# A change to a kernel

A Trainium2 kernel in raw Bass. Each change is traced through the code before it is run; then its result is given, and at the end why.

## The inputs

The reference program's inputs, by name, type and shape:

~~~text
x: float32 [32, 64, 512]
ctx_1024: float32 [32, 64, 128]
mask_SxS2_ff0: float32 [64, 64]
L0_attn_Wq_d: float32 [512, 12]
L0_attn_bq_d: float32 [12]
L0_attn_W_qk: float32 [12, 128]
L0_attn_b_qk: float32 [128]
L0_attn_Wkv_d: float32 [512, 4]
L0_attn_bkv_d: float32 [4]
L0_attn_Wv_u: float32 [4, 512]
L0_attn_bv_u: float32 [512]
L0_attn_Wo: float32 [512, 512]
L0_attn_bo: float32 [512]
L0_ffn_W_up: float32 [512, 512]
L0_ffn_gate_w: float32 [4, 512]
L0_ffn_expert_bias: float32 [4]
L0_ffn_lora_A: float32 [4, 8, 512]
L0_ffn_lora_B: float32 [4, 512, 8]
L1_attn_up_w: float32 [128, 512]
L1_attn_gate_w: float32 [128, 512]
L1_attn_local_point: float32 [128]
L1_attn_local_approx_output: float32 [512, 128]
L1_attn_fuse_weight: float32 [512, 128, 6]
L1_attn_discount_factor: float32 [6]
L1_attn_ffn_gate_w: float32 [1248, 512]
L1_attn_ffn_up_w: float32 [1248, 512]
L1_attn_ffn_down_w: float32 [512, 1248]
L1_xattn_Wq: float32 [64, 64]
L1_xattn_Wk: float32 [64, 64]
L1_xattn_Wv: float32 [64, 64]
L1_xattn_Wskip: float32 [64, 64]
L1_ffn_gate_w: float32 [512, 8]
L1_ffn_up_w: float32 [512, 1024]
L1_ffn_down_w: float32 [1024, 512]
L1_ffn_fc1_w: float32 [512, 256]
L1_ffn_fc2_w: float32 [256, 512]
L1_ffn_expert_w: float32 [256, 256]
L1_ffn_ln_gamma: float32 [512]
L1_ffn_ln_beta: float32 [512]
~~~

## The kernel

This version passes the check below. Parts that the changes do not touch are left out, as marked.

~~~python
import math
from contextlib import ExitStack
import concourse.bass as bass
from concourse import mybir
F32 = mybir.dt.float32
F16 = mybir.dt.float16
BF16 = mybir.dt.bfloat16
ALU = mybir.AluOpType
ACT = mybir.ActivationFunctionType
AX = mybir.AxisListType
NSEQ, S, D = 32, 64, 512
TOK = NSEQ * S
NT = TOK // 128
KB = D // 128
NC = 4
TC = NT // NC
CH = 128 * TC
EPS = 1e-5
H = 32
DL = 4
QL = 12
DH = D // H
G8 = 8
XS = 2.0 ** 8
WS = 2.0 ** 8
HS = 2.0 ** 2
FS = 2.0 ** 4
# ... lines 28 to 34 stand in the diff
SD, G6 = 128, 6
FD = 1248
FB = [(i, min(128, FD - i)) for i in range(0, FD, 128)]
# ... lines 38 to 43 stand in the diff
FW = KB * FC + FU * D
NP_D, NP_C, NP_F = 16, 4, 8
PD, PC, PF = DW // NP_D, CW // NP_C, FW // NP_F
assert PD * NP_D == DW and PC * NP_C == CW and PF * NP_F == FW
# ... lines 48 to 51 left out
def wait_apart(eng, sem, value, marks):
    eng.wait_ge(sem, value)
    eng.sem_inc(marks, 1)
# ... lines 55 to 59 left out
        last = nc.tensor.transpose(ps[:, 128 * k:128 * k + 128], xn[:, 128 * k:128 * k + 128], held.ident[:])
    return last
def mm3(nc, ps, st, mv, start, stop):
    nc.tensor.matmul(ps, st[0], mv[0], start=start, stop=False)
    nc.tensor.matmul(ps, st[0], mv[1], start=False, stop=False)
    return nc.tensor.matmul(ps, st[1], mv[0], start=False, stop=stop)
# ... lines 66 to 69 left out
def split_piece(nc, pool, raw, hi, lo, loaded, loaded_at, done, done_at, marks):
    wait_apart(pool, loaded, loaded_at, marks)
    nc.gpsimd.tensor_scalar(raw, raw, WS, None, ALU.mult).then_inc(done, 1)
    wait_apart(pool, done, done_at + 1, marks)
    nc.gpsimd.tensor_copy(hi, raw).then_inc(done, 1)
    wait_apart(pool, done, done_at + 2, marks)
    nc.gpsimd.tensor_tensor(lo, raw, hi, ALU.subtract).then_inc(done, 1)
def setup_stage(nc, held, a):
    with ExitStack() as es:
        def sb(name, shape, dt=F32):
            return es.enter_context(nc.sbuf_tensor(name, shape, dt))
        def sem(name):
            held.used_up.append(nc.alloc_semaphore(name))
            return held.used_up[-1]
        def pb(name, shape):
            return es.enter_context(nc.psum_tensor(name, shape, F32))
# ... lines 86 to 135 left out
        with nc.Block() as block:
            @block.sync
            def _(sp):
# ... lines 139 to 150 left out
            def _(pool):
# ... lines 152 to 177 left out
            def _(v):
                made = 0
                def step(ins):
                    nonlocal made
                    made += 1
                    ins.then_inc(cast, 1)
                nc.vector.memset(kq_raw[:], 0.0).then_inc(kq_clear, 1)
                step(nc.vector.memset(held.wkq[:, :, 96 + 2 * QL:97 + 2 * QL], 0.0))
# ... lines 186 to 191 stand in the diff
                step(nc.vector.tensor_tensor(held.sel_low[:], held.sel_low[:], sel_q[:], ALU.add))
                step(nc.vector.tensor_scalar(not_q[:], sel_q[:], -1.0, 1.0, ALU.mult, ALU.add))
                step(nc.vector.tensor_scalar(held.mask_bs[:], held.mask_b[:], AS, None, ALU.mult))
                step(nc.vector.tensor_reduce(held.onehot[:], sel_o[:], AX.X, ALU.max))
                for e in range(EX4):
                    step(nc.vector.memset(held.rank[:, e:e + 1], float(EX4 - e)))
# ... lines 198 to 206 left out
                nc.vector.tensor_tensor(growth[:, 1:G6], disc[:, 1:G6], disc[:, 0:G6 - 1],
                                        ALU.subtract).then_inc(growth_ready, 1)
# ... lines 209 to 299 left out
def update_tile(v, nc, held, c, i, ready, x_sum, scale, read, marks, credit=1):
# ... lines 301 to 306 left out
    apart, stats = marks
# ... lines 308 to 315 left out
class Weights:
    def __init__(self, nc, held, es, name, dram, hi, lo, pieces, width):
        self.nc, self.held, self.dram, self.hi, self.lo, self.pieces, self.width = nc, held, dram, hi, lo, pieces, width
        self.raw = es.enter_context(nc.sbuf_tensor(name + "_raw", [128, 2, width], F32))
        self.loaded = [held.sems.enter_context(nc.semaphore(f"{name}_loaded_{j}")) for j in range(2)]
        self.split = held.sems.enter_context(nc.semaphore(name + "_split"))
    def fetch(self, sp):
        width = self.width
        with sp.Fori(0, self.pieces // 2) as q:
            for j in range(2):
                sp.wait_ge(self.split, 6 * q + 3 * j + 3)
                sp.dma_start(self.raw[:, j, :],
                             self.dram[:, bass.ds((2 * q + j) * width, width)]).then_inc(self.loaded[j], 16)
    def divide(self, pool):
        nc, width = self.nc, self.width
        pool.sem_inc(self.split, 6)
        with pool.Fori(0, self.pieces // 2) as q:
            for j in range(2):
                part = bass.ds((2 * q + j) * width, width)
                split_piece(nc, pool, self.raw[:, j, :], self.hi[:, part], self.lo[:, part], self.loaded[j],
                            16 * q + 16, self.split, 6 * q + 3 * j + 6, self.held.apart)
        pool.wait_ge(self.split, 3 * self.pieces + 6)
NU = 2 * TC
UH = H // 2
def soft_unit(nc, v, sems, bufs, u, slot, credit=0):
    s_ready, top_ready, t_ready, sub_ready = sems
    p_s, top, prob = bufs
# ... lines 343 to 363 left out
def high_pt(nc, act, sems, pt, p_t, u, slot, credit=0):
# ... lines 365 to 370 left out
def low_pt(nc, v, pt_high, pt_ready, pt, p_t, u, slot):
    for b in range(2):
        v.wait_ge(pt_high, 2 * u + b + 1)
        nc.vector.scalar_tensor_tensor(pt[1][:, slot, b, :], p_t[:, b, :], PS, pt[0][:, slot, b, :],
                                       ALU.mult, ALU.subtract).then_inc(pt_ready, 1)
def stage_a(nc, held, a):
    with ExitStack() as es:
        def sb(name, shape, dt=F32):
            return es.enter_context(nc.sbuf_tensor("a_" + name, shape, dt))
        def sem(name):
            held.used_up.append(nc.alloc_semaphore("a_" + name))
            return held.used_up[-1]
        def pb(name, shape):
            return es.enter_context(nc.psum_tensor("a_" + name, shape, F32))
        PR = 96
        KQ = 97 + 2 * QL
        N = NC * 2 * TC
        bd = held.bd
        xn = sb("xn", [128, 2, D])
        xt = sb("xt", [128, KB, CH])
        kf = sb("kf", [128, CH])
        kh = sb("kh", [128, CH], F16)
# ... lines 393 to 405 stand in the diff
        p_m = pb("p_m", [128, D])
        p_f = pb("p_f", [128, 2, D])
# ... lines 408 to 421 stand in the diff
            return [(kind, c - 1 if kind in "ZO" else c + 1, i) for kind, i in ring[j]
                    if (c > 0 if kind in "ZO" else c + 1 < NC)]
        uses = [(kind, 0, i) for kind, i in first]
        for n in range(N):
            uses += chunk_uses(n // 8, n % 8)
        uses += [(kind, NC - 1, i) for kind, i in final]
        bank_of = {use: u % 2 for u, use in enumerate(uses)}
        bank_user = {use: uses[u - 2] for u, use in enumerate(uses) if u >= 2}
        def bank(use):
            return p_f[:, bank_of[use], :]
        rs_at = held.rs_steps = held.rs_steps + 2
# ... lines 433 to 442 stand in the diff
                for w in vb:
                    nc.gpsimd.memset(w[:], 0.0).then_inc(vb_clear, 1)
# ... lines 445 to 472 stand in the diff
                def norm(c, i):
                    if TC * c + i >= 2:
                        v.wait_ge(tr_ready, TC * c + i - 1)
                    norm_tile(nc, held, xn[:, i % 2, :], TC * c + i).then_inc(xn_ready, 1)
                def make_keys(c):
                    v.wait_ge(kf_ready, c + 1)
                    if c:
                        v.wait_ge(q_ready, 4 * c)
                    nc.vector.tensor_copy(kh[0:KQ, :], kf[0:KQ, :]).then_inc(kh_ready, 1)
                    v.wait_ge(kh_ready, c + 1)
                    nc.vector.scalar_tensor_tensor(keys[0:KQ, :], kh[0:KQ, :], held.sel_low[0:KQ, 0:1], kf[0:KQ, :],
                                                   ALU.mult, ALU.subtract).then_inc(keys_ready, 1)
                def spread(c, heads):
                    v.wait_ge(keys_ready, c + 1)
                    if c >= 2:
                        v.wait_ge(st_ready, 2 * TC * (c - 1))
                    for h in heads:
                        nc.vector.tensor_scalar(bd[0:PR, c % 2, :, h, :],
                                                keys[0:PR, :].rearrange("p (b k) -> p b k", k=S),
                                                held.mask_a[:, h:h + 1], None, ALU.mult).then_inc(bd_ready, 1)
                def values(c):
# ... lines 494 to 506 left out
                def low_query(c, g):
                    r = slice(64, 96)
                    v.wait_ge(q_high, 4 * c + g + 1)
                    nc.vector.scalar_tensor_tensor(qs[r, c % 2, g, :], bank(("Q", c, g))[r], 1.0 / WS,
                                                   qs[r, c % 2, g, :], ALU.mult, ALU.subtract).then_inc(q_low, 1)
# ... lines 512 to 517 left out
                def norm_z(t):
# ... lines 519 to 522 left out
                    if c:
                        v.wait_ge(zt_ready, c)
                    v.wait_ge(rec_ready, t + 1)
                    nc.vector.tensor_tensor(z[:, i, :, :, :], sums[:, :, :, 0:DL],
                                            rec[:].rearrange("p s (h a) -> p s h a", a=1)
                                            .broadcast_to([128, 2, UH, DL]), ALU.mult).then_inc(z_ready, 1)
                def low_z(c):
                    v.wait_ge(zt_high, c + 1)
                    nc.vector.scalar_tensor_tensor(zt[1][:], bank(("Z", c, 0)), AS, zt[0][:], ALU.mult,
                                                   ALU.subtract).then_inc(zt_low, 1)
                def update(c, i):
                    t = TC * c + i
# ... lines 535 to 578 stand in the diff
                spread(0, range(8))
                values(0)
                for g in range(4):
                    low_query(0, g)
                peak(0)
# ... lines 584 to 599 stand in the diff
                def copy_x(c, i):
                    act.wait_ge(tr_ready, TC * c + i + 1)
                    if c:
                        act.wait_ge(lat_ready, c)
                    nc.scalar.activation(xt[:, :, 128 * i:128 * i + 128],
                                         bank(("T", c, i)).rearrange("p (k n) -> p k n", k=KB),
# ... lines 606 to 624 left out
                def front(use):
                    kind, c, i = use
# ... lines 627 to 634 left out
                def shift(n):
                    c, i, slot = n // 8, n % 8 // 2, n % 2
# ... lines 637 to 666 left out
            def _(pe):
# ... lines 668 to 685 left out
                    transpose_tile(nc, held, bank(("T", c, i)), xn[:, i % 2, :]).then_inc(tr_ready, 1)
# ... lines 687 to 689 left out
                        last = nc.tensor.matmul(bank(("L", c, 0))[0:KQ], held.wkq[:, k, :], xt[:, k, :],
                                                start=k == 0, stop=k == KB - 1)
                    last.then_inc(lat_ready, 1)
                def values(c):
                    pe.wait_ge(kf_ready, c + 1)
                    for b in range(2 * TC):
                        for h in range(2):
                            last = nc.tensor.matmul(bank(("V", c, 0))[64 * h:64 * h + 64, DL * b:DL * b + DL],
                                                    kf[0:DL, 64 * b:64 * b + 64], held.ident[0:DL, 0:DL],
                                                    start=True, stop=True)
                    last.then_inc(vt_ready, 1)
# ... lines 701 to 703 left out
                        last = nc.tensor.matmul(bank(("Q", c, g))[0:PR],
                                                w[96:KQ, g, :, :].rearrange("p a n -> p (a n)"), keys[96:KQ, :],
                                                start=w is held.wqk[0], stop=w is held.wqk[1])
                    last.then_inc(q_ready, 1)
                def turn_z(c):
                    pe.wait_ge(z_ready, TC * c + TC)
                    for i in range(TC):
                        for s in range(2):
                            for g in range(2):
                                r = slice(64 * g, 64 * g + 64)
                                at = 128 * i + 64 * s
                                last = nc.tensor.matmul(bank(("Z", c, 0))[r, at:at + 64],
                                                        z[r, i, s, :, :].rearrange("p h d -> p (h d)"),
                                                        held.ident[r, r], start=True, stop=True)
# ... lines 718 to 722 left out
                    nc.tensor.matmul(bank(("O", c, i)), held.units[:], held.bvo[:], start=False,
                                     stop=True).then_inc(o_ready, 1)
                def front(use):
                    kind, c, i = use
# ... lines 727 to 739 left out
                def scores(n):
                    c, i, slot = n // 8, n % 8 // 2, n % 2
                    pe.wait_ge(bd_ready, 8 * c + 8)
                    pe.wait_ge(q_low, 4 * c + 2 * slot + 2)
                    if n:
                        pe.wait_ge(top_ready, n)
                    for gi in range(2):
                        for s in range(2):
                            at = 128 * i + 64 * s
                            last = nc.tensor.matmul(p_s[64 * s:64 * s + 64, gi, :],
                                                    qs[0:PR, c % 2, 2 * slot + gi, at:at + 64],
# ... lines 751 to 753 left out
                def turn_top(n):
                    pe.wait_ge(top_ready, n + 1)
                    if n:
# ... lines 757 to 763 stand in the diff
                    pe.wait_ge(mx_ready, n + 1)
                    if n:
                        pe.wait_ge(exp_ready, n)
                    for s in range(2):
                        at = 128 * i + 64 * s
# ... lines 769 to 775 left out
                def attend(n):
                    c, i, slot = n // 8, n % 8 // 2, n % 2
                    pe.wait_ge(pt_ready, n + 1)
                    pe.wait_ge(vb_ready, 2 * c + 2)
                    if slot == 0 and n:
                        pe.wait_ge(z_ready, n // 2)
                    for s in range(2):
                        for hp in range(4):
                            at = (DL + 1) * (UH * s + 8 * slot + 2 * hp)
# ... lines 785 to 806 left out
def stage_b(nc, held, a):
    with ExitStack() as es:
        def sb(name, shape, dt=F32):
            return es.enter_context(nc.sbuf_tensor("b_" + name, shape, dt))
        def sem(name):
            return held.sems.enter_context(nc.semaphore("b_" + name))
        def pb(name, shape):
            return es.enter_context(nc.psum_tensor("b_" + name, shape, F32))
# ... lines 815 to 821 left out
        vb = [sb("vb_high", [128, 2 * TC, G8, 2, DH + 1], F16), sb("vb_low", [128, 2 * TC, G8, 2, DH + 1], F16)]
        top = sb("top", [128, 2, UH])
        prob = sb("prob", [128, 2, UH, S])
# ... lines 825 to 831 stand in the diff
        vb_clear, vb_ready, xn_ready, tr_ready, hi_ready, xt_ready, bd_high, bd_ready, ks_ready, \
            s_ready, top_ready, sub_ready, exp_ready, t_ready, pt_high, pt_ready, v_ready, rec_ready, o_part, \
            z_ready, x_ready, stats = (sem(n) for n in (
                "vb_clear", "vb_ready", "xn_ready", "tr_ready", "hi_ready",
                "xt_ready", "bd_high", "bd_ready", "ks_ready", "s_ready", "top_ready", "sub_ready", "exp_ready", "t_ready",
# ... lines 837 to 845 stand in the diff
        rs_at = held.rs_steps = held.rs_steps + 2
        with nc.Block() as block:
            @block.sync
            def _(sp):
                with sp.Fori(0, NC) as c:
                    for i in range(TC):
                        t, b = TC * c + i, i % 2
                        sp.wait_ge(bd_ready, 2 * t + 1)
                        for k in range(KB):
                            for g in range(2):
                                at = DH * (2 * k + g)
                                sp.dma_start(kt[64 * g:64 * g + 64, b, k, :],
                                             a["ctx_t"][at:at + DH, bass.ds(128 * t, 128)]
                                             .rearrange("(a d) n -> a d n", a=1).broadcast_to([4, DH, 128])
                                             ).then_inc(kt_in[b], 16)
                        sp.wait_ge(vb_ready, VB * t + VB)
# ... lines 862 to 869 stand in the diff
                for w in vb:
                    nc.gpsimd.memset(w[:], 0.0).then_inc(vb_clear, 1)
                pool.wait_ge(vb_clear, 2)
                for h in range(2):
                    nc.gpsimd.memset(vb[0][64 * h:64 * h + 64, :, :, h, DH:DH + 1], AS).then_inc(vb_clear, 1)
                pool.wait_ge(vb_clear, 4)
# ... lines 876 to 882 stand in the diff
                        wait_apart(pool, kt_in[b], 128 * (TC // 2 * c + i // 2) + 128, held.apart)
                        for h in range(2):
                            wait_apart(pool, vb_ready if h == 0 else bd_ready, VB * t + 2 * VB if h == 0 else 2 * t + 4,
                                       held.apart)
                            nc.gpsimd.tensor_scalar(ks[:], kt[:, b, :, :].rearrange("p k n -> p (k n)"),
                                                    held.mask_bs[:, h:h + 1], None, ALU.mult).then_inc(ks_ready, 1)
                            wait_apart(pool, ks_ready, 2 * t + h + 1, held.apart)
                            wait_apart(pool, bd_high, 2 * t + h + 1, held.apart)
                            nc.gpsimd.tensor_tensor(bd[1][:, h, :, 128 * i:128 * i + 128],
                                                    ks[:].rearrange("p (k n) -> p k n", k=KB),
                                                    bd[0][:, h, :, 128 * i:128 * i + 128],
                                                    ALU.subtract).then_inc(bd_ready, 1)
                        made = VB * t + 2 * VB
                        wait_apart(pool, cd_in[b], 32 * (TC // 2 * c + i // 2) + 32, held.apart)
                        wait_apart(pool, bd_ready, 2 * t + 5, held.apart)
                        nc.gpsimd.tensor_scalar(cd[:, b, :, :], cd[:, b, :, :], AS, None, ALU.mult).then_inc(vb_ready, 1)
                        wait_apart(pool, vb_ready, made + 1, held.apart)
                        wait_apart(pool, v_ready, 2 * t + 2, held.apart)
                        halves = [(slice(64 * h, 64 * h + 64), h) for h in range(2)]
                        part = slice(2 * i, 2 * i + 2)
                        for r, h in halves:
                            nc.gpsimd.tensor_copy(vb[0][r, part, :, h, 0:DH],
                                                  cd[r, b, :, :].rearrange("p b (g d) -> p b g d", g=G8)
                                                  ).then_inc(vb_ready, 1)
                        for r, h in halves:
                            wait_apart(pool, vb_ready, made + 2 + h, held.apart)
# ... lines 909 to 919 stand in the diff
                v.sem_inc(sub_ready, 2)
                v.sem_inc(pt_ready, 2)
                v.sem_inc(z_ready, 1)
                def norm(c, i):
                    v.wait_ge(tr_ready, TC * c + i + 1)
                    norm_tile(nc, held, xn[:, i % 2, :], TC * c + i).then_inc(xn_ready, 1)
                def low_x(c, i):
                    tile = slice(128 * (i % TC), 128 * (i % TC) + 128)
                    v.wait_ge(hi_ready, TC * c + i + 1)
                    nc.vector.scalar_tensor_tensor(xt[1][:, :, tile], p_s[:, XB, :].rearrange("p (k n) -> p k n", k=KB),
                                                   XS, xt[0][:, :, tile], ALU.mult, ALU.subtract).then_inc(xt_ready, 1)
# ... lines 931 to 934 left out
                def norm_o(c, j):
                    u, slot, i = NU * c + j, j % 2, j // 2
# ... lines 937 to 953 left out
                def update(c, i):
                    t = TC * c + i
                    v.wait_ge(z_ready, 2 * t + 3)
                    nc.vector.tensor_tensor(held.X[:, t, :], held.X[:, t, :],
                                            o[:, i % 2, :, :, :, :].rearrange("p k q h d -> p (k q h d)"),
                                            ALU.add).then_inc(x_ready, 1)
                    stats_tile(v, nc, held, c, i, x_ready, t + 1, (held.apart, stats))
# ... lines 961 to 1089 left out
def stage_c(nc, held, a):
    with ExitStack() as es:
        def sb(name, shape, dt=F32):
            return es.enter_context(nc.sbuf_tensor(name, shape, dt))
        def sem(name):
            return held.sems.enter_context(nc.semaphore("c_" + name))
        def pb(name, shape):
            return es.enter_context(nc.psum_tensor(name, shape, F32))
# ... lines 1098 to 1100 left out
        top = sb("c_top", [128, 2])
# ... lines 1102 to 1125 left out
                def norm(c, i):
                    v.wait_ge(t_ready, TC * c + i + 1)
                    norm_tile(nc, held, xn[:, i % 2, :], TC * c + i).then_inc(xn_ready, 1)
# ... lines 1129 to 1160 left out
                def update(c, i):
                    t = TC * c + i
                    v.wait_ge(out_ready, t + 1)
                    nc.vector.scalar_tensor_tensor(held.X[:, t, :], p_out[:, i % 2, :], 1.0 / (XS * WS),
                                                   held.X[:, t, :], ALU.mult, ALU.add).then_inc(updated, 1)
                    stats_tile(v, nc, held, c, i, updated, t + 3, (held.apart, stats))
# ... lines 1167 to 1246 left out
def stage_d(nc, held, a):
    with ExitStack() as es:
        def sb(name, shape, dt=F32):
            return es.enter_context(nc.sbuf_tensor(name, shape, dt))
        def sem(name):
            return held.sems.enter_context(nc.semaphore("d_" + name))
# ... lines 1253 to 1263 left out
        p_up = es.enter_context(nc.psum_tensor("d_p_up", [128, 4, D], F32))
        p_y = es.enter_context(nc.psum_tensor("d_p_y", [128, TC, D], F32))
        xn_ready, t_ready, hi_ready, xt_ready, up_ready, terms_in, sg_ready, keep_ready, val_ready, \
            hh_ready, h_ready, down_done, y_ready, y_read, stats = (sem(n) for n in (
                "xn_ready", "t_ready", "hi_ready", "xt_ready", "up_ready", "terms_in", "sg_ready",
# ... lines 1269 to 1287 stand in the diff
                v.sem_inc(val_ready, 1)
                v.sem_inc(y_read, 1)
                def prepare(c):
# ... lines 1291 to 1296 left out
                def values(c):
# ... lines 1298 to 1327 left out
                def update(c):
                    for i in range(TC):
                        update_tile(v, nc, held, c, i, y_ready, p_y[:, i, :], HS * WS, y_read, (held.apart, stats))
# ... lines 1331 to 1339 left out
            def _(act):
# ... lines 1341 to 1343 left out
                def values(c):
# ... lines 1345 to 1370 left out
            def _(pe):
                pe.sem_inc(t_ready, 2)
                pe.sem_inc(down_done, NH)
                def turn(c):
                    pe.wait_ge(val_ready, NV * c + 1)
                    for i in range(TC):
                        pe.wait_ge(xn_ready, TC * c + i + 1)
                        transpose_tile(nc, held, p_up[:, i, :], xn[:, i % 2, :]).then_inc(t_ready, 1)
                def up(c, j):
                    slot = 2 * (j % 2)
                    if j == 2:
# ... lines 1382 to 1403 stand in the diff
                        last.then_inc(down_done, 1)
                def products(c, more):
                    pe.wait_ge(xt_ready, TC * c + TC)
                    for j in range(3):
                        up(c, j)
                    for d in range(G6 + 1):
                        down(c, d)
# ... lines 1411 to 1418 left out
                    pe.sem_inc(down_done, 1)
# ... lines 1420 to 1423 left out
def stage_e(nc, held, a):
    M = 128
    with ExitStack() as es:
        def sb(name, shape, dt=F32):
            return es.enter_context(nc.sbuf_tensor("e_" + name, shape, dt))
        def sem(name):
            return held.sems.enter_context(nc.semaphore("e_" + name))
        def pb(name, shape):
            return es.enter_context(nc.psum_tensor("e_" + name, shape, F32))
        NJ = 2 * KB
# ... lines 1434 to 1443 left out
        top = sb("top", [128, 2, NJ])
# ... lines 1445 to 1450 left out
        w_in, clear, wkq_ready, wkq_in, xn_ready, m_ready, keys_ready, s_ready, \
            top_ready, sub_ready, exp_ready, den_ready, prob_ready, t_ready, pt0_ready, pt1_ready, o_ready, \
            o_read, stats = (sem(n) for n in (
# ... lines 1454 to 1499 left out
                def norm(c, i):
                    t = TC * c + i
                    v.wait_ge(o_ready, t + 1)
                    norm_tile(nc, held, xn[:, i % TC, :], t).then_inc(xn_ready, 1)
# ... lines 1504 to 1520 left out
                def values(c, i):
                    t = TC * c + i
                    v.wait_ge(t_ready, t + 3)
                    v.wait_ge(o_ready, t + 3)
                    nc.vector.tensor_copy(pt[:, i % 2, 1, :], p_t[:, 1, :]).then_inc(pt1_ready, 1)
                def update(c, i):
                    t = TC * c + i
                    v.wait_ge(o_ready, t + 5)
                    nc.vector.tensor_tensor(held.X[:, t, :], p_o[:], held.X[:, t, :], ALU.add).then_inc(o_read, 1)
                    stats_tile(v, nc, held, c, i, o_read, t + 2, (held.apart, stats))
# ... lines 1531 to 1569 left out
                def values(c, i):
                    t = TC * c + i
                    act.wait_ge(t_ready, t + 3)
                    act.wait_ge(o_ready, t + 3)
                    nc.scalar.activation(pt[:, i % 2, 0, :], p_t[:, 0, :], ACT.Copy).then_inc(pt0_ready, 1)
# ... lines 1575 to 1600 left out
                def make_keys(c, i):
                    t = TC * c + i
                    pe.wait_ge(ctx_in[i % 2], 16 * (TC // 2 * c + i // 2) + 16)
                    pe.wait_ge(keys_ready, t + 4)
                    nc.tensor.matmul(p_m[:, 0:M], wkq[:], ctx[:, i % TC, :], start=True, stop=True)
                    nc.tensor.matmul(p_m[:, M:2 * M], ctx[:, i % TC, :], wv[:], start=True,
                                     stop=True).then_inc(m_ready, 1)
# ... lines 1608 to 1657 left out
def stage_f(nc, held, a, out):
    with ExitStack() as es:
        def sb(name, shape, dt=F32):
            return es.enter_context(nc.sbuf_tensor("f_" + name, shape, dt))
        def sem(name):
            return held.sems.enter_context(nc.semaphore("f_" + name))
# ... lines 1664 to 1681 left out
        p_up = es.enter_context(nc.psum_tensor("f_p_up", [128, 4, D], F32))
# ... lines 1683 to 1691 left out
        up_w = [w[:, 0:KB * FC].rearrange("p (k n) -> p k n", k=KB) for w in (held.wf_hi, held.wf_lo)]
        dn_w = [w[:, KB * FC:FW].rearrange("p (b n) -> p b n", b=FU) for w in (held.wf_hi, held.wf_lo)]
        out_t = out.rearrange("(t p) n -> p t n", p=128)
        rs_at = held.rs_steps = held.rs_steps + 2
        with nc.Block() as block:
# ... lines 1697 to 1842 left out
            def _(pe):
# ... lines 1844 to 1878 left out
                def up(c, f):
# ... lines 1880 to 1889 left out
                def down(c, f):
# ... lines 1891 to 1917 left out
def build(nc, a, out):
    held = Held()
    with ExitStack() as es:
        def sb(name, shape, dt=F32):
            return es.enter_context(nc.sbuf_tensor(name, shape, dt))
        held.sems = es
        held.used_up = []
        held.apart = es.enter_context(nc.semaphore("apart"))
        held.rs_ready = es.enter_context(nc.semaphore("rs_ready"))
        held.rs_steps = 0
        held.X = sb("X", [128, NT, D])
        held.mv = sb("mv", [128, NT, 2])
        held.st = sb("st", [128, TC, 6])
        held.mvc = sb("mvc", [128, TC, 2])
        held.ve = sb("ve", [128, NT])
        held.rstd = sb("rstd", [128, NT, 1])
        held.mhalf = sb("mhalf", [128, NT])
# ... lines 1935 to 1940 stand in the diff
        held.mk01 = sb("mk01", [128, S], BF16)
        held.mk2 = sb("mk2", [S, S], BF16)
        held.nlp = sb("nlp", [128, 1])
        held.growth = sb("growth", [128, G6])
        held.gam = sb("gam", [128, D])
        held.bet = sb("bet", [128, D])
        held.ebias = sb("ebias", [128, EX4])
        held.rank = sb("rank", [128, EX4])
        held.lora_b = sb("lora_b", [EX4 * R8, D])
        held.wd_hi = sb("wd_hi", [128, DW], F16)
        held.wd_lo = sb("wd_lo", [128, DW], F16)
        with ExitStack() as early:
            def se(name, shape, dt=F32):
                return early.enter_context(nc.sbuf_tensor(name, shape, dt))
            held.wc_hi = se("wc_hi", [128, CW], F16)
            held.wc_lo = se("wc_lo", [128, CW], F16)
            with ExitStack() as first:
                def sf(name, shape, dt=F32):
                    return first.enter_context(nc.sbuf_tensor(name, shape, dt))
# ... lines 1960 to 1971 left out
        held.wf_hi = sb("wf_hi", [128, FW], F16)
        held.wf_lo = sb("wf_lo", [128, FW], F16)
# ... lines 1974 to 1979 left out
def kernel(**inputs):
# ... lines 1981 to 1984 left out
    L = lambda w: on_partitions(np, w)
# ... lines 1986 to 1988 left out
    w_d_up = np.concatenate([i["L1_attn_up_w"].T, i["L1_attn_gate_w"].T, i["L1_attn_ffn_gate_w"].T,
                             i["L1_attn_ffn_up_w"].T], 1)
    w_d_dn = np.concatenate([i["L1_attn_local_approx_output"].T, fuse.transpose(2, 1, 0).reshape(G6 * SD, D),
# ... lines 1992 to 1994 left out
    arrays = {
# ... lines 1996 to 1999 left out
        "Wkvq": np.concatenate([i["L0_attn_Wkv_d"], i["L0_attn_Wq_d"]], 1),
        "bq_d": i["L0_attn_bq_d"], "bkv_rep": np.tile(i["L0_attn_bkv_d"], 24),
        "W_qk": i["L0_attn_W_qk"], "b_qk": i["L0_attn_b_qk"],
        "Wv_uT": i["L0_attn_Wv_u"].T, "bv_uT": i["L0_attn_bv_u"].reshape(4, 128).T, "Wo": i["L0_attn_Wo"], "bo": i["L0_attn_bo"],
# ... lines 2004 to 2010 stand in the diff
                               L(i["L1_ffn_down_w"])], 1),
        "expertT": i["L1_ffn_expert_w"].T, "fc2": i["L1_ffn_fc2_w"],
        "gamma": i["L1_ffn_ln_gamma"], "beta": i["L1_ffn_ln_beta"],
    }
    arrays = {k: np.ascontiguousarray(v) for k, v in arrays.items()}
# ... lines 2016 to 2021 left out
~~~

## The check

Each version is built for the chip and then run in the instruction-level simulator with its race detector on. The run must end, and the outputs must be finite and agree with the reference within bounds. A version can fail by a data race, a semaphore race, a deadlock, NaN or inf, wrong values, a read of memory that it has not written, or a refusal by the build. The simulator fills memory that was never written with NaN and refuses most reads of bytes that still belong to an earlier tile. The race detector takes semaphore waits and drains, with what follows from them, as order. Queue order serves between TensorE's matmuls and transposes, except in the row-tile case below; on another engine it does not order a compute instruction's write after an earlier compute instruction's read, whatever the distance. It also counts as data races, when nothing orders them, two engines on one PSUM bank and 32-partition quadrant, reads included; two matmuls from different row tiles of one tiling mode into one bank and quadrant; and two Pool instructions in which different Q7 cores both read or both write the same 16 partitions, the cores being counted from each operand's start partition. A wait on an engine's compute instruction covers its earlier compute instructions. Most reads of SBUF or PSUM bytes last written under another tensor's name are refused, padding included.

## Change 1, to the kernel above

~~~diff
--- before.py
+++ after.py
@@ -28,7 +28,7 @@
 PS = 2.0 ** 14
 AS = 2.0 ** 6
 SH = 2.0 ** 14
-TOP = 10 * math.log(2.0)
+TOP = 2 * math.log(2.0)
 EX4, R8 = 4, 8
 CG = EX4 + EX4 * R8
 CW = KB * (D + CG)
@@ -38,6 +38,16 @@
 UPD = 2 * SD + 2 * FD
 DND = G6 + 1 + len(FB)
 DW = KB * UPD + DND * D
+ORDER_D = ([("up", j) for j in range(3)] + [("down", d) for d in range(G6 + 1)]
+           + [block for j in range(3, 1 + len(FB)) for block in (("up", j), ("down", G6 + j - 2))]
+           + [("down", DND - 2), ("down", DND - 1)])
+AT_D, EARLY_D = {}, 6
+def up_columns(j):
+    return ([(0, SD), (SD, SD)] if j == 0 else
+            [(2 * SD + half * FD + FB[j - 1][0], FB[j - 1][1]) for half in range(2)])
+for kind, number in ORDER_D:
+    AT_D[kind, number] = sum(2 * KB * up_columns(b)[0][1] if k == "up" else D
+                             for k, b in ORDER_D[:ORDER_D.index((kind, number))])
 INT, LAT, NE = 1024, 256, 8
 FU, FL = INT // 128, LAT // 128
 FC = INT + LAT + NE
@@ -186,6 +196,7 @@
                 v.wait_ge(pat, 20)
                 step(nc.vector.tensor_reduce(held.mask_a[:], sel_a[:], AX.X, ALU.add, negate=True))
                 step(nc.vector.tensor_reduce(held.mask_b[:], sel_b[:], AX.X, ALU.add))
+                step(nc.vector.tensor_copy(held.ident16[:], held.ident[:]))
                 step(nc.vector.tensor_reduce(sel_q[:], held.ident[:, 96 + QL:96 + 2 * QL], AX.X, ALU.add))
                 step(nc.vector.tensor_reduce(held.sel_low[:], held.ident[:, 32:64], AX.X, ALU.add))
                 v.wait_ge(cast, made)
@@ -393,13 +404,13 @@
         keys = sb("keys", [128, CH], F16)
         qs = sb("qs", [104, 2, 4, CH], F16)
         vb = [sb("vb_high", [128, 2, 2 * TC, 2, DL + 1], F16), sb("vb_low", [128, 2, 2 * TC, 2, DL + 1], F16)]
-        top = sb("top", [128, 2, UH])
+        top = sb("top", [128, 2, UH], BF16)
         ex = sb("ex", [128, 2, 2, D])
         pt = [sb("pt_high", [128, 3, 2, D], F16), sb("pt_low", [128, 3, 2, D], F16)]
         rec = sb("rec", [128, 2, UH])
         z = sb("z", [128, TC, 2, UH, DL])
         zt = [sb("zt_high", [128, CH], F16), sb("zt_low", [128, CH], F16)]
-        raw = sb("wc_raw", [128, 2, PC])
+        raw = sb("w_raw", [128, 2, PD])
         p_s = pb("p_s", [128, 2, D])
         p_st = pb("p_st", [128, 2, D])
         p_v = pb("p_v", [128, D])
@@ -408,14 +419,16 @@
         vb_clear, xn_ready, tr_ready, xt_ready, lat_ready, kf_ready, kh_ready, keys_ready, bd_ready, vt_ready, \
             vb_high, vb_ready, q_ready, q_high, q_low, s_ready, top_ready, m_ready, mx_ready, st_ready, exp_ready, \
             pt_high, pt_ready, v_ready, rec_ready, z_ready, zt_ready, zt_high, zt_low, o_ready, x_read, bn_ready, \
-            stats, wc_split = (sem(n) for n in (
+            stats, w_split = (sem(n) for n in (
                 "vb_clear", "xn_ready", "tr_ready", "xt_ready", "lat_ready", "kf_ready", "kh_ready", "keys_ready",
                 "bd_ready", "vt_ready", "vb_high", "vb_ready", "q_ready", "q_high", "q_low", "s_ready", "top_ready",
                 "m_ready", "mx_ready", "st_ready", "exp_ready", "pt_high", "pt_ready", "v_ready", "rec_ready",
-                "z_ready", "zt_ready", "zt_high", "zt_low", "o_ready", "x_read", "bn_ready", "stats", "wc_split"))
-        wc_in = [sem(f"wc_in_{b}") for b in range(2)]
-        ring = {0: [("T", 0), ("T", 1)], 1: [("T", 2), ("Z", 0)], 2: [("T", 3), ("O", 0)], 3: [("L", 0), ("O", 1)],
-                4: [("O", 2), ("V", 0)], 5: [("Q", 0), ("Q", 1)], 6: [("Q", 2), ("Q", 3)], 7: [("O", 3)]}
+                "z_ready", "zt_ready", "zt_high", "zt_low", "o_ready", "x_read", "bn_ready", "stats", "w_split"))
+        w_in = [sem(f"w_in_{b}") for b in range(2)]
+        pieces = [(a["w_c"], held.wc_hi, held.wc_lo, slice(PC * q, PC * q + PC)) for q in range(NP_C)]
+        pieces += [(a["w_d"], held.wd_hi, held.wd_lo, slice(PD * q, PD * q + PD)) for q in range(EARLY_D)]
+        ring = {0: [("T", 0), ("T", 1)], 1: [("T", 2), ("T", 3)], 2: [("L", 0), ("Z", 0)], 3: [("V", 0)],
+                4: [("Q", 0), ("Q", 1)], 5: [("Q", 2), ("O", 0)], 6: [("Q", 3), ("O", 1)], 7: [("O", 2), ("O", 3)]}
         first = [("T", 0), ("T", 1), ("T", 2), ("T", 3), ("L", 0), ("V", 0), ("Q", 0), ("Q", 1), ("Q", 2), ("Q", 3)]
         final = [("Z", 0), ("O", 0), ("O", 1), ("O", 2), ("O", 3)]
         def chunk_uses(c, j):
@@ -433,10 +446,10 @@
         with nc.Block() as block:
             @block.sync
             def _(sp):
-                for q in range(NP_C):
+                for q, (dram, _, _, part) in enumerate(pieces):
                     if q >= 2:
-                        sp.wait_ge(wc_split, 3 * q - 3)
-                    sp.dma_start(raw[:, q % 2, :], a["w_c"][:, PC * q:PC * q + PC]).then_inc(wc_in[q % 2], 16)
+                        sp.wait_ge(w_split, 3 * q - 3)
+                    sp.dma_start(raw[:, q % 2, 0:part.stop - part.start], dram[:, part]).then_inc(w_in[q % 2], 16)
             @block.gpsimd
             def _(pool):
                 rstd_all(nc, pool, held, rs_at)
@@ -445,28 +458,33 @@
                 pool.wait_ge(vb_clear, 2)
                 for h in range(2):
                     nc.gpsimd.memset(vb[0][64 * h:64 * h + 64, :, :, h, DL:DL + 1], AS).then_inc(vb_clear, 1)
+                pool.wait_ge(vb_clear, 4)
                 def low_p(n):
                     pool.wait_ge(pt_high, n + 1)
                     nc.gpsimd.tensor_tensor(pt[1][:, n % 3, :, :], ex[:, n % 2, :, :], pt[0][:, n % 3, :, :],
                                             ALU.subtract).then_inc(pt_ready, 1)
                 def split_step(m):
                     q, b = m // 3, m // 3 % 2
-                    part = slice(PC * q, PC * q + PC)
+                    _, hi, lo, part = pieces[q]
+                    piece = raw[:, b, 0:part.stop - part.start]
                     if m % 3 == 0:
-                        pool.wait_ge(wc_in[b], 16 * (q // 2) + 16)
-                        nc.gpsimd.tensor_scalar(raw[:, b, :], raw[:, b, :], WS, None, ALU.mult).then_inc(wc_split, 1)
+                        pool.wait_ge(w_in[b], 16 * (q // 2) + 16)
+                        nc.gpsimd.tensor_scalar(piece, piece, WS, None, ALU.mult).then_inc(w_split, 1)
                     elif m % 3 == 1:
-                        pool.wait_ge(wc_split, m)
-                        nc.gpsimd.tensor_copy(held.wc_hi[:, part], raw[:, b, :]).then_inc(wc_split, 1)
+                        pool.wait_ge(w_split, m)
+                        nc.gpsimd.tensor_copy(hi[:, part], piece).then_inc(w_split, 1)
                     else:
-                        pool.wait_ge(wc_split, m)
-                        nc.gpsimd.tensor_tensor(held.wc_lo[:, part], raw[:, b, :], held.wc_hi[:, part],
-                                                ALU.subtract).then_inc(wc_split, 1)
+                        pool.wait_ge(w_split, m)
+                        nc.gpsimd.tensor_tensor(lo[:, part], piece, hi[:, part], ALU.subtract).then_inc(w_split, 1)
+                steps = 3 * len(pieces)
+                ahead = 3 * NP_C + 2
+                for m in range(ahead):
+                    split_step(m)
                 for n in range(N):
                     low_p(n)
-                    if 4 <= n < 4 + 3 * NP_C:
-                        split_step(n - 4)
-                pool.wait_ge(wc_split, 3 * NP_C)
+                    if ahead + n < steps:
+                        split_step(ahead + n)
+                pool.wait_ge(w_split, steps)
             @block.vector
             def _(v):
                 v.wait_ge(held.rs_ready, rs_at)
@@ -535,44 +553,58 @@
                     v.wait_ge(o_ready, t + 1)
                     nc.vector.scalar_tensor_tensor(held.X[:, t, :], bank(("O", c, i)), 1.0 / (AS * WS),
                                                    held.X[:, t, :], ALU.mult, ALU.add).then_inc(x_read, 1)
+                def measure(c, i):
+                    t = TC * c + i
                     v.wait_ge(x_read, t + 1)
                     nc.vector.bn_stats(held.st[:, i, :], held.X[:, t, :]).then_inc(bn_ready, 1)
                     v.wait_ge(bn_ready, t + 1)
                     nc.vector.bn_aggr(held.mv[:, t, :], held.st[:, i, :]).then_inc(stats, 1)
-                def tasks(c, j):
+                def before_peak(c, j):
                     more, tail = c + 1 < NC, c > 0
-                    if j == 0:
-                        if c > 1:
-                            update(c - 2, 3)
+                    if j == 0 and c > 1:
+                        update(c - 2, 2)
+                        update(c - 2, 3)
+                    if j == 3 and tail:
+                        low_z(c - 1)
+                    if j == 4 and more:
+                        values(c + 1)
+                    if j == 5 and more:
+                        low_query(c + 1, 0)
+                        low_query(c + 1, 1)
+                    if j == 6:
                         if more:
-                            norm(c + 1, 2)
-                    if j == 1 and more:
-                        norm(c + 1, 3)
-                    if j == 2 and tail:
-                        low_z(c - 1)
-                    if j == 3 and tail:
-                        update(c - 1, 0)
-                    if j == 4:
+                            low_query(c + 1, 2)
+                        if tail:
+                            update(c - 1, 0)
+                    if j == 7:
                         if more:
-                            make_keys(c + 1)
+                            low_query(c + 1, 3)
                         if tail:
                             update(c - 1, 1)
-                    if j == 5:
+                def after_peak(c, j):
+                    more, tail = c + 1 < NC, c > 0
+                    if j == 0 and more:
+                        norm(c + 1, 2)
+                        norm(c + 1, 3)
+                    if j == 1 and c > 1:
+                        measure(c - 2, 2)
+                        measure(c - 2, 3)
+                    if j == 2 and c + 2 < NC:
+                        norm(c + 2, 0)
+                        norm(c + 2, 1)
+                    if j == 3 and more:
+                        make_keys(c + 1)
+                    if j == 4 and more:
+                        spread(c + 1, range(0, 4))
+                    if j == 5 and more:
+                        spread(c + 1, range(4, 6))
+                    if j == 6:
                         if more:
-                            values(c + 1)
-                            spread(c + 1, range(0, 4))
+                            spread(c + 1, range(6, 8))
                         if tail:
-                            update(c - 1, 2)
-                    if j == 6 and more:
-                        low_query(c + 1, 0)
-                        low_query(c + 1, 1)
-                        spread(c + 1, range(4, 8))
-                    if j == 7 and more:
-                        low_query(c + 1, 2)
-                        low_query(c + 1, 3)
-                        if c + 2 < NC:
-                            norm(c + 2, 0)
-                            norm(c + 2, 1)
+                            measure(c - 1, 0)
+                    if j == 7 and tail:
+                        measure(c - 1, 1)
                 for i in range(TC):
                     norm(0, i)
                 make_keys(0)
@@ -584,16 +616,22 @@
                 norm(1, 0)
                 norm(1, 1)
                 for n in range(N + 2):
+                    if n < N:
+                        before_peak(n // 8, n % 8)
                     if n + 1 < N:
                         peak(n + 1)
                     if n >= 3 and n % 2:
                         norm_z((n - 3) // 2)
                     if n < N:
-                        tasks(n // 8, n % 8)
-                update(NC - 2, 3)
+                        after_peak(n // 8, n % 8)
+                for i in range(2, TC):
+                    update(NC - 2, i)
                 low_z(NC - 1)
+                for i in range(2, TC):
+                    measure(NC - 2, i)
                 for i in range(TC):
                     update(NC - 1, i)
+                    measure(NC - 1, i)
                 v.wait_ge(stats, NT)
             @block.scalar
             def _(act):
@@ -757,7 +795,7 @@
                         pe.wait_ge(mx_ready, n)
                     for gi in range(2):
                         last = nc.tensor.matmul(p_m[96:104, 128 * gi:128 * gi + 128], top[:, n % 2, 8 * gi:8 * gi + 8],
-                                                held.ident[:], start=True, stop=True)
+                                                held.ident16[:], start=True, stop=True)
                     last.then_inc(m_ready, 1)
                 def scores_t(n):
                     c, i, slot = n // 8, n % 8 // 2, n % 2
@@ -825,7 +863,6 @@
         pt = [sb("pt_high", [128, 2, 2, D], F16), sb("pt_low", [128, 2, 2, D], F16)]
         rec = sb("rec", [128, 2, UH])
         o = sb("o", [128, 2, KB, 4, 2, DH])
-        raw = sb("wd_raw", [128, 2, PD])
         p_s = pb("p_s", [128, 4, D])
         p_t = pb("p_t", [128, 2, D])
         p_v = pb("p_v", [128, 2, D])
@@ -837,9 +874,6 @@
                 "pt_high", "pt_ready", "v_ready", "rec_ready", "o_part", "z_ready", "x_ready", "stats"))
         kt_in = [sem(f"kt_in_{b}") for b in range(2)]
         cd_in = [sem(f"cd_in_{b}") for b in range(2)]
-        wd_in = [sem(f"wd_in_{b}") for b in range(2)]
-        wd_split = sem("wd_split")
-        assert NP_D == NT
         VB = 5
         XB = 2
         ctx_b = a["ctx"].rearrange("(b k) n -> k b n", k=S)
@@ -862,8 +896,6 @@
                         for h in range(2):
                             sp.dma_start(cd[64 * h:64 * h + 64, b, :, :],
                                          ctx_b[:, bass.ds(2 * t, 2), :]).then_inc(cd_in[b], 16)
-                        sp.wait_ge(wd_split, 3 * t + 3)
-                        sp.dma_start(raw[:, b, :], a["w_d"][:, bass.ds(PD * t, PD)]).then_inc(wd_in[b], 16)
             @block.gpsimd
             def _(pool):
                 nc.clear_and_free_semaphores(held.used_up)
@@ -876,7 +908,6 @@
                 rstd_all(nc, pool, held, rs_at)
                 pool.sem_inc(vb_ready, 2 * VB)
                 pool.sem_inc(bd_ready, 3)
-                pool.sem_inc(wd_split, 6)
                 with pool.Fori(0, NC) as c:
                     for i in range(TC):
                         t, b = TC * c + i, i % 2
@@ -909,11 +940,6 @@
                             nc.gpsimd.tensor_tensor(vb[1][r, part, :, h, 0:DH],
                                                     cd[r, b, :, :].rearrange("p b (g d) -> p b g d", g=G8),
                                                     vb[0][r, part, :, h, 0:DH], ALU.subtract).then_inc(vb_ready, 1)
-                        piece = bass.ds(PD * t, PD)
-                        wait_apart(pool, vb_ready, made + VB, held.apart)
-                        split_piece(nc, pool, raw[:, b, :], held.wd_hi[:, piece], held.wd_lo[:, piece], wd_in[b],
-                                    16 * (TC // 2 * c + i // 2) + 16, wd_split, 3 * t + 6, held.apart)
-                pool.wait_ge(wd_split, 3 * NT + 6)
             @block.vector
             def _(v):
                 v.wait_ge(held.rs_ready, rs_at)
@@ -1269,19 +1295,30 @@
                 "keep_ready", "val_ready", "hh_ready", "h_ready", "down_done", "y_ready", "y_read", "stats"))
         NU = 1 + NF
         NV = DND - 1
-        up_w = [w[:, 0:KB * UPD].rearrange("p (k n) -> p k n", k=KB) for w in (held.wd_hi, held.wd_lo)]
-        dn_w = [w[:, KB * UPD:DW].rearrange("p (b n) -> p b n", b=DND) for w in (held.wd_hi, held.wd_lo)]
+        both = (held.wd_hi, held.wd_lo)
         rows = [128] * (G6 + 1) + [n for _, n in FB]
-        late = Weights(nc, held, es, "wf", a["w_f"], held.wf_hi, held.wf_lo, NP_F, PF)
+        raw = sb("w_raw", [128, 2, PD])
+        w_in = [sem(f"w_in_{b}") for b in range(2)]
+        w_split = sem("w_split")
+        pieces = [(a["w_d"], held.wd_hi, held.wd_lo, slice(PD * q, PD * q + PD)) for q in range(EARLY_D, NP_D)]
+        pieces += [(a["w_f"], held.wf_hi, held.wf_lo, slice(PF * q, PF * q + PF)) for q in range(NP_F)]
+        def split_by(column):
+            return 3 * max(0, (column - 1) // PD + 1 - EARLY_D)
         rs_at = held.rs_steps = held.rs_steps + 2
         with nc.Block() as block:
             @block.sync
             def _(sp):
-                late.fetch(sp)
+                for q, (dram, _, _, part) in enumerate(pieces):
+                    if q >= 2:
+                        sp.wait_ge(w_split, 3 * q - 3)
+                    sp.dma_start(raw[:, q % 2, 0:part.stop - part.start], dram[:, part]).then_inc(w_in[q % 2], 16)
             @block.gpsimd
             def _(pool):
                 rstd_all(nc, pool, held, rs_at)
-                late.divide(pool)
+                for q, (_, hi, lo, part) in enumerate(pieces):
+                    split_piece(nc, pool, raw[:, q % 2, 0:part.stop - part.start], hi[:, part], lo[:, part],
+                                w_in[q % 2], 16 * (q // 2) + 16, w_split, 3 * q, held.apart)
+                pool.wait_ge(w_split, 3 * len(pieces))
             @block.vector
             def _(v):
                 v.wait_ge(held.rs_ready, rs_at)
@@ -1382,22 +1419,26 @@
                         pe.wait_ge(terms_in, 2 * c + 2)
                     if j > 2:
                         pe.wait_ge(val_ready, NV * c + G6 + j - 1)
-                    at, n = (0, SD) if j == 0 else (2 * SD + FB[j - 1][0], FB[j - 1][1])
-                    step = SD if j == 0 else FD
+                    at, n = AT_D["up", j], up_columns(j)[0][1]
+                    if split_by(at + 2 * KB * n):
+                        pe.wait_ge(w_split, split_by(at + 2 * KB * n))
                     for half in range(2):
-                        cols = slice(at + half * step, at + half * step + n)
                         for k in range(KB):
-                            last = mm3(nc, p_up[0:n, slot + half, :], [w[:, k, cols] for w in up_w],
+                            cols = slice(at + (half * KB + k) * n, at + (half * KB + k) * n + n)
+                            last = mm3(nc, p_up[0:n, slot + half, :], [w[:, cols] for w in both],
                                        [x[:, k, :] for x in xt], k == 0, k == KB - 1)
                     last.then_inc(up_ready, 1)
                 def down(c, d):
                     n = rows[d]
+                    part = slice(AT_D["down", d], AT_D["down", d] + D)
+                    if split_by(part.stop):
+                        pe.wait_ge(w_split, split_by(part.stop))
                     pe.wait_ge(h_ready, DND * c + d + 1)
                     if d == 0:
                         pe.wait_ge(y_read, TC * c + 1)
                     for i in range(TC):
                         last = mm3(nc, p_y[:, i, :], [h[0:n, d % NH, 128 * i:128 * i + 128] for h in hid],
-                                   [w[0:n, d, :] for w in dn_w], d == 0, d == DND - 1)
+                                   [w[0:n, part] for w in both], d == 0, d == DND - 1)
                         if d == DND - 1:
                             last.then_inc(y_ready, 1)
                     if d < DND - 1:
@@ -1935,6 +1976,7 @@
         held.ident = sb("ident", [128, 128])
         held.ones = sb("ones", [128, 128])
         held.onehot = sb("onehot", [128, 128], BF16)
+        held.ident16 = sb("ident16", [128, 128], BF16)
         held.mask_a = sb("mask_a", [96, 8])
         held.mask_b = sb("mask_b", [128, 2])
         held.mask_bs = sb("mask_bs", [128, 2])
@@ -2004,7 +2046,9 @@
         "w_c": np.concatenate([L(i["L0_ffn_W_up"].T), L(np.concatenate([i["L0_ffn_gate_w"].T, lora_a], 1))], 1),
         "expert_bias": i["L0_ffn_expert_bias"],
         "lora_B": i["L0_ffn_lora_B"].transpose(0, 2, 1).reshape(EX4 * R8, D),
-        "w_d": np.concatenate([L(w_d_up), L(w_d_dn)], 1),
+        "w_d": np.concatenate([w_d_dn[128 * b:128 * b + 128] if kind == "down" else
+                               np.concatenate([L(w_d_up[:, at:at + n]) for at, n in up_columns(b)], 1)
+                               for kind, b in ORDER_D], 1),
         "local_point": i["L1_attn_local_point"], "discount": i["L1_attn_discount_factor"],
         "Wk": i["L1_xattn_Wk"], "Wq": i["L1_xattn_Wq"], "WvT": i["L1_xattn_Wv"].T, "WskipT": i["L1_xattn_Wskip"].T,
         "w_f": np.concatenate([L(np.concatenate([i["L1_ffn_up_w"], i["L1_ffn_fc1_w"], i["L1_ffn_gate_w"]], 1)),
~~~

### Trace

1. Hunks in order.
 - `TOP` goes from 10 ln 2 to 2 ln 2.
 - `ORDER_D`, `AT_D`, `EARLY_D` and `up_columns` describe a new column order for `w_d`.
 - Setup copies `held.ident` into `held.ident16`.
 - Stage A: `top` becomes BF16, `raw` widens to PD, `pieces` holds 4 w_c and 6 w_d pieces, and `ring` is reordered. Pool gains `wait_ge(vb_clear, 4)` and new split steps.
 - The stage A Vector schedule splits into `before_peak` and `after_peak`, with `measure` taken out of `update`. `turn_top` uses `ident16`.
 - Stage B loses its w_d loading. Stage D loads 10 w_d and 8 w_f pieces, and PE waits on `w_split`.
 - The host array `w_d` is reordered.

2. Layout. FB has 10 blocks, the last of 96, so DND = 17, UPD = 2752, DW = 11008 + 8704 = 19712 and PD = 1232. `ORDER_D` has 3 + 7 + 16 + 2 = 28 entries: up 0..10, and down 0..6, 7..14, 15, 16. Each appears once. The widths are 10·1024 + 768 + 17·512 = 19712 = DW. The host writes `L(w_d_up[:, at:at + n])` per half, and the kernel reads `at + (half * KB + k) * n`. These agree if `L` is k-major, as the old `"p (k n)"` view required. The slice `w_d_dn[128 * b:...]` matches the old `"p (b n)"` view. The last block needs padded rows; the lines that finish `w_d_dn` are left out.

3. Who writes `ident16`? `tensor_copy` follows `v.wait_ge(pat, 20)`, and the next printed reduce reads `held.ident` after that same wait. `step` advances `made`, so `wait_ge(cast, made)` still counts correctly. Waits on `cast` by other engines, if any, are left out. The reader is in a later block.

4. Is a BF16 `top` legal? The peak's lines are left out. `tensor_reduce(held.onehot[:], ..., ALU.max)` already writes BF16 with max. In `turn_top` both operands are now BF16, and the output `p_m[96:104]` stays fp32 at column tile 96. An identity product carries a BF16 value exactly, and its 8 significant bits fit F16 within range. A rounded maximum shifts a whole row equally, and the `AS` ones column of `vb` gives a denominator with the same shift. The true score can exceed the shift by more than before, but the lower `TOP` leaves more headroom under F16 maximum: 2^2 against 2^10. For small values the low half retains an error near 2^-25 against a peak near 2^2. Values hold.

5. Ring banks, middle chunk: T0 T1 T2 T3 L Z V Q0 Q1 Q2 O0 Q3 O1 O2 O3, each waiting for the reader two uses earlier. Can a reader sit behind a `peak` that PE has not served?
 - Q0 follows Z: `low_z` before peak 3. Q1 follows V: `values` before peak 4.
 - Q2 and O0 follow Q0 and Q1: `low_query` before peak 5. Q3 follows Q2 and O1 follows O0: before peak 6.
 - O2 follows Q3 and O3 follows O1: before peak 7. The next T0 and T1 follow O2 and O3: `update(c - 2, 2)` and `(c - 2, 3)` before peak 0.
 Every Vector reader comes before its step's peak and consumes a bank filled a step earlier. T2, T3, L, Z and V replace banks read on ScalarE.

6. Ends of the ring. c = 0 has T T T T L V Q0..Q3. V follows T3, Q0 follows L, and Q3 follows Q1, read before peak 5. c = 3 has Z O0..O3: Z follows O2 of chunk 1, read before peak 0, and O1 follows Z, read before peak 3. In the tail, final Z and O0 follow O2 and O3 of chunk 2; `update(NC - 2, i)` for i = 2, 3 precedes `low_z(NC - 1)`. No cycle appears in the printed order; PE's own loop is left out.

7. Inputs. `norm(c + 1, 2)` and `(c + 1, 3)` after peak 0 wait for T0 and T1 of the same j, already fed by norms after peak 2 of the previous chunk. `norm(c + 2, 0)` waits `tr_ready` 4c+7, which T2 of j = 1 supplies. `make_keys` after peak 3 precedes Q at j = 4. `spread` ends after peak 6, before `scores` of 8c+8. `q_low` reaches 4(c+1)+2 at j = 5 and 4(c+1)+4 at j = 7, before each score that needs it. `norm_z` of the chunk's last tile runs at j = 1, and Z is at j = 2.

8. Does splitting `update` break its counters? Updates run in t order: 0 at j 6, 1 at j 7, 2 and 3 at the next j 0. Measures also rise in t, and wait `x_read` t+1 and `bn_ready` t+1. `held.st[:, i]` is rewritten four tiles later; the wait on `bn_ready` t+2 covers the earlier `bn_aggr` of t. Closed.

9. Stage A Pool. steps = 30 and ahead = 14: m = 0..13 run first, then n = 0..15 give 14..29. Piece 2's DMA waits `w_split` 3, when piece 0 is finished; piece 9 waits 24, when piece 7 is. Each `w_in[b]` has one transfer in flight, as the Trainium skill's DMA page advises. Memsets at partitions 64-127 use other Q7 cores than full-width ops; the GPSIMD page says consecutive Pool instructions are no barrier between the cores. The added `wait_ge(vb_clear, 4)` meets exactly 2 + 2 increments, so the early splits are ordered.

10. Stage B removals. `wait_apart(pool, vb_ready, made + VB)` kept half-partition subtracts away from the split. Does the next tile lack that order? With t' = t + 1 the first compute waits `VB * t' + 2 * VB` = made + 5, the same value. The cd and kt reload waits remain.

11. Stage D. `split_piece` starts at 3q and waits 3q+1 and 3q+2; the loader waits 3q-3. `split_by(19712)` = 3·(15 + 1 - 6) = 30, reached after ten pieces. Columns below 7392 were split in stage A and need no wait. The w_f pieces fit, 1156 ≤ 1232. Nothing in the Pool chain waits for PE's products. Semaphore counts do not grow.

12. SBUF in stage A, per partition. Stage tensors: 4096 + 8192 + 2048 + 1024 + 1024 + 8192 + 640 + 64 + 8192 + 12288 + 128 + 2048 + 2048 + 9856 = 59840. Printed held tensors including wc come to 128876. That is 188716. `bd`, from its indexing in F16, is 2·8·8·64·2 = 16384, giving 205100 against about 212,800. `wkq` is 1936 and the `wqk` pair 1536, leaving about 4,200 for the output weights, `bvo`, `units` and small columns such as `sel_low`, whose declarations are left out. An F16 weight pair takes 2048; F16 `bvo` and `units` take 1280 and would fit, while F32 forms take 2560 and would be over. This is undecided.

13. Forecast: no order, count or value fault was found. The riskiest new access is PE's read of late `wd` columns in stage D, closed by `pe.wait_ge(w_split, split_by(...))`. The remaining doubt is the tight stage A allocation, then unseen waits. A pass is most likely.

Verdict before the run: it passes the check (chance of passing: 71 in 100).

### Result

The version passed the check. It also gave the right result on a Trainium2 chip.

## Why change 1 passed

A near version failed with a data race:

~~~text
RaceCondition: Serialization hazard (Pool instruction with Q7 core 0 writing SBUF partitions 64-79 then Pool instruction with Q7 core 4 writing SBUF partitions 64-79): the earlier instruction is Pool instruction #32 and engine Pool is only synchronized with Pool instructions through #30 when the current instruction issues; two Q7 cores both reading, or both writing, the same 16 SBUF partitions at the same time can corrupt data and hang the Pool engine (seen on trn2 hardware). Make the Pool engine wait for the earlier instruction's completion before it issues the current one.
Earlier instruction:
[cut]
~~~

From that version to this one:

~~~diff
--- before.py
+++ after.py
@@ -459,4 +459,5 @@
                 for h in range(2):
                     nc.gpsimd.memset(vb[0][64 * h:64 * h + 64, :, :, h, DL:DL + 1], AS).then_inc(vb_clear, 1)
+                pool.wait_ge(vb_clear, 4)
                 def low_p(n):
                     pool.wait_ge(pt_high, n + 1)
~~~

The easiest place to break was Pool's start in stage A. Setup ends with memsets of `vb[0][64 * h:64 * h + 64, :, :, h, DL:DL + 1]`. Cores are counted from the operand's start partition, so at h = 1 core 0 writes partitions 64-79. The change then adds `for m in range(ahead): split_step(m)` directly after setup. Its first step waits only on `w_in`, then scales `piece`, which starts at partition 0, so core 4 writes 64-79.

The added `pool.wait_ge(vb_clear, 4)` counts both full memsets and both half ones (2 + 2), so the split starts after they complete. Without it, the near run reported core 0 then core 4 writing 64-79, with Pool synchronized only through #30 and the earlier write at #32. Likely #32 is the h = 1 memset and the later instruction is the first split's `tensor_scalar`; the message does not name them.

The rule comes from the check and the message. The GPSIMD page agrees that consecutive Pool instructions are no barrier between cores. In the kernel before, the first Pool compute after the memsets was `low_p(0)`, behind `pool.wait_ge(pt_high, n + 1)`. That wait is likely ordered after the memsets through Vector's `values(0)`, whose lines are left out.

The trace in hindsight. Step 9 decided it: it saw that half-partition memsets and full-width splits use different cores, and closed this with `wait_ge(vb_clear, 4)`. The recount agrees: 30 split steps, 14 ahead, `w_split` 30 in stage D, made + 5 in step 10, and 205100 bytes in step 12. Step 13 named the late `wd` read as riskiest, while the near run broke at step 9's place.

The pass settles step 12's open allocation: stage A fits. It also settles step 2's padded last block, step 3's unseen `cast` waits, step 4's unseen peak and step 6's unseen PE loop, so far as the tested run reaches. Steps 2, 4 and 12 leaned on left-out lines, step 12 guessing dtypes for `bd`, `wkq` and `wqk`.

To carry over. When Pool work is moved earlier to follow memsets that start at partition 64, check that a wait or an explicit drain covering the memsets' completion stands before the first Pool instruction that starts at partition 0 and writes the memsets' partitions.
